# A change to a kernel

A Trainium2 kernel in raw Bass. Each change is traced through the code before it is run; then its result is given, and at the end why.

## The inputs

From the reference program:

~~~python
kernel_name = 'mk_gnn_resnorm_d4_gnn_r8_927f0b'
~~~

The reference program's inputs, by name, type and shape:

~~~text
x: float32 [12500, 64]
src: int32 [200000]
dst: int32 [200000]
edge_attr_64: float32 [200000, 64]
L0_gnn_W: float32 [64, 256]
L0_gnn_att_src: float32 [4, 64]
L0_gnn_att_dst: float32 [4, 64]
L0_gnn_bias: float32 [256]
L0_gnn_Wl: float32 [256, 64]
L0_gnn_bl: float32 [64]
L2_gnn_We_w: float32 [64, 64]
L2_gnn_We_b: float32 [64]
L2_gnn_eps: float32 [1, 1]
L2_gnn_W1: float32 [64, 128]
L2_gnn_b1: float32 [128]
L2_gnn_W2: float32 [128, 64]
L2_gnn_b2: float32 [64]
L3_gnn_Wl1: float32 [128, 64]
L3_gnn_bl1: float32 [128]
L3_gnn_Wr1: float32 [128, 64]
L3_gnn_Wl2: float32 [32, 128]
L3_gnn_bl2: float32 [32]
L3_gnn_Wr2: float32 [32, 128]
L3_gnn_Wl3: float32 [128, 32]
L3_gnn_bl3: float32 [128]
L3_gnn_Wr3: float32 [128, 32]
L3_gnn_Wl4: float32 [64, 128]
L3_gnn_bl4: float32 [64]
L3_gnn_Wr4: float32 [64, 128]
~~~

## The kernel

This version passes the check below. Parts that the changes do not touch are left out, as marked.

~~~python
import math
from contextlib import ExitStack
import concourse.bass as bass
from concourse import mybir
F32 = mybir.dt.float32
BF16 = mybir.dt.bfloat16
F16 = mybir.dt.float16
I16 = mybir.dt.int16
I32 = mybir.dt.int32
ALU = mybir.AluOpType
ACT = mybir.ActivationFunctionType
X_AXIS = mybir.AxisListType.X
P = 128
N_NODES = 12500
N_EDGES = 200000
D = 64
H = 4
HID = 128
LAT = 32
TILES = -(-N_NODES // P)
TAIL = N_NODES - (TILES - 1) * P
NPAD = TILES * P
C = 4
GE = P * C
SLOTS = 8
ROUNDS = -(-N_EDGES // (GE * SLOTS))
GROUPS = ROUNDS * SLOTS
FULL_GROUPS = N_EDGES // GE
EDGE_TAIL_P = (N_EDGES - FULL_GROUPS * GE) // C
TB = 7
BLOCKS = TILES // TB
HALF = TB * P // 2
NEG_SLOPE = 0.2
# ... lines 34 to 40 stand in the diff
STEPS = KT // TB
CHUNK = 8
CHUNKS = KT * P // CHUNK
PER_TILE = P // CHUNK
WIDE_ROW = TILES * CHUNK
COLS = GROUPS * C
# ... lines 47 to 52 stand in the diff
UNIT = (TILES + 1) * LAT
assert STEPS * TB == KT and 2 * STEPS == BLOCKS and sum(PIECES) == TILES and WIDE_ROW % 2 == 0
assert PAIRS * 2 * TB == TILES and SLOTS % 4 == 0 and SLOTS & (SLOTS - 1) == 0 and (N_EDGES - FULL_GROUPS * GE) % C == 0
class Chain:
    def __init__(self, eng, sem):
        self.eng, self.sem, self.base, self.it, self.per, self.n = eng, sem, 0, 0, 0, 0
# ... lines 59 to 61 left out
        self.it, self.per, self.n = it, per, 0
# ... lines 63 to 67 left out
        self.base, self.it, self.per, self.n = per, it, per, 0
# ... lines 69 to 71 left out
        self.it, self.per, self.n = 0, 0, 0
def build(nc, x, edge_attr, src_r, dst_r, dst_b, src_c, dst_c, w, out):
    ctx = ExitStack()
    with ctx:
        def sb(name, shape, dt=F32):
            return ctx.enter_context(nc.sbuf_tensor(name, shape, dt))
        def sem(name):
            return ctx.enter_context(nc.semaphore(name))
# ... lines 80 to 86 stand in the diff
            dict(name="sage4", parts=3, n=D, row=3 * D),
        ]
        slots_free = {parts: sem(f"slots_free_{parts}") for parts in (1, 3)}
        gathered = {parts: [sem(f"gathered_{parts}_{s}") for s in range(SLOTS)] for parts in (1, 3)}
        for ps in passes:
            dt = F32 if ps["parts"] == 1 else BF16
            ps["table"] = nc.dram_tensor(f"table_{ps['name']}", (NPAD, ps["row"]), dt, kind="Internal").ap()
            ps["table_tiles"] = ps["table"].rearrange("(t p) w -> p t w", p=P)
            ps["slots_free"], ps["gathered"] = slots_free[ps["parts"]], gathered[ps["parts"]]
            if ps["parts"] == 1:
                for key in ("first_hot", "first_agg", "first_acc", "rest_hot", "rest_agg", "rest_acc"):
                    ps[key] = sem(f"{key}_{ps['name']}")
# ... lines 99 to 106 stand in the diff
        step_sem = {key: sem(key) for key in step_users}
        def block_count(key, name, b):
            return b + (step_users[key].index(name) * BLOCKS + 1)
        tables_before, xp_before, stored = [], [], PAIRS
# ... lines 111 to 117 stand in the diff
        pair_hot, pair_agg, pair_acc = sem("pair_hot"), sem("pair_agg"), sem("pair_acc")
        piece_loaded = [sem(f"piece_loaded_{j}") for j in range(len(PIECES))]
# ... lines 120 to 128 left out
        rows_free, rows_cut, messages_ready = sem("rows_free"), sem("rows_cut"), sem("messages_ready")
        hot_in, hot_distance = sem("hot_in"), sem("hot_distance")
# ... lines 131 to 137 stand in the diff
        prep_t, span_in, span_red = sem("prep_t"), sem("span_in"), sem("span_red")
# ... lines 139 to 147 left out
        product_read = sem("product_read")
# ... lines 149 to 164 stand in the diff
        NODE = sb("NODE", [P, TILES])
# ... lines 166 to 168 left out
        IDENT = sb("IDENT", [P, P])
        ZEROS = sb("ZEROS", [P, GATW], BF16)
        ZERO = ZEROS[:, 0:P]
# ... lines 172 to 174 left out
        dstb = arena(2 * GE, dt=I32).rearrange("p (a e) -> p a e", a=2)
        gat_slots = arena(SLOTS * C * GAT_ROW)
# ... lines 177 to 179 left out
        onehot_h = [onehots[:, q, :].bitcast(BF16)[:, 0:C * P].rearrange("p (c v) -> p c v", c=C) for q in range(2)]
# ... lines 181 to 191 stand in the diff
        RING = arena(6272, dt=BF16, at=RING_AT).rearrange("p (b v) -> p b v", b=TILES)
        SRC16 = arena((COLS + ROUND_COLS) // 2, dt=I16, at=INDEX_AT)
        taken[0] = 0
        STAGE = arena(TILES * P, dt=BF16)
        MARKS = arena(8 * 512, dt=BF16)
        IOTA16 = arena(WIDE_ROW // 2, dt=F16)
# ... lines 198 to 216 left out
        TARGETS = sb("TARGETS", [P, STEPS + 1])
        INFO = sb("INFO", [P, 2], I32)
        GAINS = sb("GAINS", [P, STEPS], I32)
        rangev = sb("rangev", [P, 2 * H])
        WIDE = sb("WIDE", [P, 1], I32)
        big = sb("big", [P, TB * H * D])
# ... lines 223 to 230 stand in the diff
            slots = slots if ps["parts"] == 1 else slots.bitcast(BF16)
            ps["buf"] = slots.rearrange("p (s c w) -> p s c w", s=SLOTS, c=C)
            if k + 1 < len(passes) and passes[k + 1]["parts"] == 3:
                ps["rows"] = table_rows[:, 0:TB * passes[k + 1]["row"]].rearrange("p (t w) -> p t w", t=TB)
# ... lines 235 to 244 left out
        used = [0]
# ... lines 246 to 252 stand in the diff
        max_mask, max_ones, max_new = early(P, GE), early(P, P), early(P, H)
# ... lines 254 to 266 left out
        MST = sb("MST", [P, 2, D])
        CV = sb("CV", [P, D])
        Web = sb("Web", [P, D])
        epsb = sb("epsb", [P, 1])
# ... lines 271 to 290 left out
        ps_gat = ps_exp_all[:, 64:64 + TB * D]
        ps_exp = ps_exp_all[:, 0:C * 2 * H].rearrange("p (c k) -> p c k", c=C)
        def units(lo, cols):
            return ARENA[:, lo * UNIT:lo * UNIT + (TILES + 1) * cols].rearrange("p (t k) -> p t k", k=cols)
# ... lines 295 to 300 stand in the diff
            (att[:, 1, :], w["L0_gnn_att_dst"].rearrange("h d -> (h d)").partition_broadcast(D)),
# ... lines 302 to 323 left out
        def upper_halves(ap):
            dims = ["a", "b", "c", "d"][:len(ap.shape) - 1]
            lead = " ".join(dims[:-1] + [""]) if len(dims) > 1 else ""
            last = dims[-1]
# ... lines 328 to 331 left out
        def wide(eng):
            return eng.value_load(WIDE[0:1, 0:1], min_val=0, max_val=1)
        def settle(eng):
            eng.sem_inc(waits_passed, 1)
# ... lines 336 to 373 left out
        def cold_rounds(eng, turns, r0, cold_round):
            gain, share, base, first, upto = turns
# ... lines 376 to 379 left out
            first, upto = eng.snap(first, min_val=0, max_val=ROUNDS), eng.snap(upto, min_val=0, max_val=ROUNDS)
# ... lines 381 to 403 left out
        def _(sp):
            for dst, src in const_loads:
                sp.dma_start(dst, src).then_inc(loaded, 16)
            def feed(k):
                ps = passes[k]
                order = full_order[k]
                def load_dst(s, g):
                    sp.wait_ge(dstb_free, g + 1)
                    sp.dma_start(dstb[:, s % 2, :], dst_b[bass.ds(g, 1), :].rearrange("a e -> (a e)").partition_broadcast(P)).then_inc(dstb_loaded[s % 2], 16)
# ... lines 413 to 446 stand in the diff
                sp.dma_start(src_raw, src_c).then_inc(raw_loaded, 16)
# ... lines 448 to 451 left out
                sp.dma_start(RANGES[0:1, :], ranges.rearrange("p k -> (p k)").unsqueeze(0)).then_inc(ranges_loaded, 16)
# ... lines 453 to 470 left out
            def feed_dense(k):
                ps = passes[k]
                row, before = ps["row"], tables_before[k - 1]
                half = len(PIECES) // 2
                if ps["name"] == "dev":
                    sp.wait_ge(build_over, 1)
                    for q in range(2):
# ... lines 478 to 480 left out
                        sp.dma_start(XP_flat[:, :], ps["nodes"][:, q * SRC_HALF * row:(q + 1) * SRC_HALF * row]).then_inc(xp_loaded, 16)
# ... lines 482 to 487 left out
                per = 2 if passes[k - 1]["name"] in STORING else 1
                def load_nodes(e, c):
# ... lines 490 to 502 stand in the diff
            with sp.Fori(0, PAIRS) as b:
# ... lines 504 to 522 left out
        def _(pool):
# ... lines 524 to 532 left out
            pool.iota(big[:, 0:GROUPS], [[1, GROUPS]], base=0, channel_multiplier=0, allow_small_or_imprecise_dtypes=True).then_inc(group_numbers, 1)
# ... lines 534 to 550 left out
            def gather_all(k):
                ps, order = passes[k], full_order[k]
                pool.wait_ge(table_done, 16 * tables_before[k])
                with pool.Fori(0, ROUNDS) as i:
                    for s in range(SLOTS):
                        pool.wait_ge(ps["slots_free"], i * SLOTS + (order * GROUPS + s + 1))
                        pool.wait_ge(idx_loaded[s], i * 16 + (order * ROUNDS * 16 + 16))
                        settle(pool)
                        gather(ps, s)
            def gather_cold(k):
                ps = passes[k]
                pool.wait_ge(table_done, 16 * tables_before[k])
                with pool.Fori(0, pool.value_load(INFO[0:1, 1:2], min_val=1, max_val=ROUNDS)) as i:
                    for s in range(SLOTS):
                        pool.reg_add(taken_slots, taken_slots, 1)
                        pool.wait_ge(ps["slots_free"], pool.snap(taken_slots, min_val=1, max_val=8 * GROUPS))
# ... lines 567 to 590 left out
        def node_tensor(pe, k, b):
# ... lines 592 to 596 left out
            if ps["name"] == "gat":
                for j in range(2 * TB):
                    last = pe.transpose(ps_turn[:, j * P:(j + 1) * P], big[:, j * P:(j + 1) * P], IDENT[:, :])
# ... lines 600 to 602 left out
            for j in range(TB):
                last = pe.transpose(ps_turn[0:kdim, j * P:(j + 1) * P], big[:, j * kdim:(j + 1) * kdim], IDENT[:, :])
# ... lines 605 to 609 left out
            for q in range(2):
                last = pe.matmul(ps_hid[:, 512 * q:512 * q + HALF], wa[:, :], bigT[0:kdim, q * HALF:(q + 1) * HALF], start=True, stop=True)
            last.then_inc(step_sem["hidden"], 1)
            pe.wait_ge(step_sem["relued"], block_count("relued", ps["name"], b))
            for j in range(TB):
                last = pe.matmul(ps_out[:, j * m:(j + 1) * m], hid[:, j * P:(j + 1) * P], wb[:, :], start=True, stop=True)
            last.then_inc(step_sem["product"], 1)
        def gat_product(pe, b):
            pe.wait_ge(step_sem["copied"], block_count("copied", "gat", b))
# ... lines 619 to 621 left out
            for j in range(TB):
                for q in range(2):
                    last = pe.matmul(ps_gat[:, j * D:(j + 1) * D], bigT[:, (2 * j + q) * P:(2 * j + q + 1) * P], MST[:, q, :],
                                     start=(q == 0), stop=(q == 1))
            last.then_inc(step_sem["product"], 1)
        @block.tensor
        def _(pe):
# ... lines 629 to 644 left out
            for k in range(2):
                last = pe.matmul(ps_agg[:, 0:D], biasb[:, k, :], Wl[:, k, :], start=(k == 0), stop=(k == 1))
            last.then_inc(prep_t, 1)
# ... lines 648 to 650 left out
            with pe.Fori(0, PAIRS) as b:
                pe.wait_ge(score_in, b + 1)
                settle(pe)
                for q in range(2):
                    for j in range(TB):
                        last = pe.transpose(ps_turn[0:D, q * 1024 + j * P:q * 1024 + (j + 1) * P],
                                            big[:, (q * TB + j) * D:(q * TB + j + 1) * D], IDENT[:, :])
                    last.then_inc(score_t, 1)
                for q in range(2):
                    pe.wait_ge(score_c, b * 2 + (q + 1))
                    for j in range(q * TB, (q + 1) * TB):
                        last = pe.matmul(ps_out[:, j * 2 * H:(j + 1) * 2 * H], bigT[0:D, j * P:(j + 1) * P], Wa[:, :], start=True, stop=True)
                last.then_inc(score_mm, 1)
# ... lines 664 to 666 left out
            def pass_tensor(k):
                ps = passes[k]
                gat = ps["name"] == "gat"
                n, parts, buf = ps["n"], ps["parts"], ps["buf"]
                hots = [onehot[0], onehot[1], onehot_rest] if parts == 1 else [onehot_h[0], onehot_h[1], onehot_rest_h]
                def aggregate(hot, s, done):
                    sums = ps_sums[hot]
                    if gat:
# ... lines 675 to 681 stand in the diff
                        for q in range(parts):
                            if gat:
                                lhs, rhs = hots[hot][:, c, :], msg[:, s % 2, c, :]
                            elif parts == 1:
# ... lines 686 to 692 stand in the diff
                    count = pe.snap(rest, min_val=1, max_val=GROUPS * TILES)
# ... lines 694 to 705 left out
                def expand(g, lo, hi):
# ... lines 707 to 709 left out
                    with pe.Fori(lo, hi) as t:
# ... lines 711 to 713 left out
                        for c in range(C):
                            for q in range(3):
                                last = pe.matmul(ps_exp[:, c, :], nodehot[:, c * P:(c + 1) * P],
                                                 VALS[:, bass.ds(t, 1), q, :].rearrange("p a k -> p (a k)"),
                                                 start=False, stop=False)
                        last.then_inc(expand_done, 1)
                    pe.matmul(ps_exp_all[:, 0:C * 2 * H], ZERO[:, :], ZERO[:, 0:C * 2 * H],
                              start=False, stop=True).then_inc(expand_open, 1)
                def one_round(i):
                    for s in range(SLOTS):
                        g = i * SLOTS + s
                        load_spans(pe, spans, s, g)
                        last = (s - 1) % SLOTS, *last_span(pe, spans, s)
# ... lines 727 to 729 left out
                        further_tiles(*last)
                        if gat:
                            fill(6)
                            pe.wait_ge(messages_ready, g * 2 + 2)
                            settle(pe)
                            pe.wait_ge(ps["first_hot"], g + 2)
# ... lines 736 to 744 stand in the diff
                            pe.wait_ge(ps["first_acc"], g + 1)
# ... lines 746 to 749 left out
                pe.wait_ge(pass_open, full_order[k] + 1)
# ... lines 751 to 756 left out
                def dense(b, late=None):
# ... lines 758 to 760 left out
                    if gat:
                        pe.wait_ge(step_sem["copied"], block_count("copied", "gat", b))
# ... lines 763 to 768 left out
            def build_tensor():
# ... lines 770 to 774 left out
                def count(c, marks, opens, closes):
                    for q in range(2):
                        at = (c % 2) * 1024 + q * 512
                        last = pe.matmul(ps_turn[:, at:at + WIDE_ROW // 2], marks[:, 0:P], marks[:, P + q * (WIDE_ROW // 2):P + (q + 1) * (WIDE_ROW // 2)],
                                         start=opens, stop=closes)
                    return last
                with pe.Fori(0, CHUNKS // 4) as i:
                    pe.reg_load(bounds, RANGES[0:1, bass.ds(i * 8, 8)])
                    for c in range(4):
                        pairs = pe.snap(bounds[2 * c + 1], min_val=0, max_val=COLS // 2)
                        at = (c % 2) * 2048
# ... lines 786 to 801 left out
                        count(c, MARKS[:, at + 1024:at + 2048], False, True).then_inc(chunk_done, 1)
# ... lines 803 to 805 left out
            def dense_unit(k, t, u, srcs):
                ps = passes[k]
                n = 3 * ps["n"]
                XP = XP_flat[:, 0:srcs * n].rearrange("p (b w) -> p b w", b=srcs)
                for half in range(2):
# ... lines 811 to 813 left out
                    for j in pieces:
                        pe.wait_ge(piece_loaded[j], u * 16 + (16 * pieces_before(k, j) + 16))
                        settle(pe)
                        for b in range(PIECE_AT[j], PIECE_AT[j] + PIECES[j]):
                            last = pe.matmul(ps_dense[half][:, 0:n], RING[:, b, :], XP[:, b, :],
                                             start=(b == PIECE_AT[pieces[0]]), stop=(j == pieces[-1] and b == PIECE_AT[j] + PIECES[j] - 1))
                        last.then_inc(piece_used[j], 1)
            def pass_dense(k):
                ps = passes[k]
                n, buf, row = ps["n"], ps["buf"], ps["row"]
                dev = ps["name"] == "dev"
                def cold_round(r):
                    pe.reg_add(arrived, arrived, 16 * C)
                    for s in range(SLOTS):
                        lo, hi = load_four(pe, spans, s, r * SLOTS + s)
# ... lines 829 to 874 left out
            with pe.If(wide(pe) > 0):
                with pe.Fori(0, GROUPS) as g:
                    pe.wait_ge(max_diag, g + 1)
                    for h in range(H):
                        last = pe.matmul(ps_turn[:, h * GE:(h + 1) * GE], max_ones, max_diags[:, h, :, :].rearrange("p c v -> p (c v)"),
# ... lines 880 to 892 left out
        def _(act):
# ... lines 894 to 900 left out
            act.activation(WSELF[:, :, :], WSELF[:, :, :], ACT.Exp).then_inc(self_exp, 1)
# ... lines 902 to 914 left out
            def node_scalar(k, b, blk):
# ... lines 916 to 932 left out
                act.wait_ge(rows_ready[k + 1], b + 1)
                if name == "sage4":
                    act.dma_start(out[bass.ds(blk * (TB * P), TB * P), :].rearrange("(t p) d -> p t d", p=P),
                                  X[:, bass.ds(blk * TB, TB), :]).then_inc(out_done, 16)
# ... lines 937 to 939 left out
                if name in STORING:
                    source, cols = ps["rows"], nxt["row"] // 3
                    act.wait_ge(table_done, b * 32 + tables_before[k] * 16)
                    settle(act)
                    for q in range(3):
                        act.activation(source[:, :, q * cols:(q + 1) * cols],
                                       upper_halves(parts_of(TB * cols)[q]).rearrange("p (t k) -> p t k", t=TB), ACT.Copy).then_inc(rows_cut, 1)
                    act.wait_ge(rows_cut, b * 3 + (STORING.index(name) * BLOCKS * 3 + 3))
                    act.sem_inc(rows_free, 1)
                    act.dma_start(nxt["nodes"][:, bass.ds(blk * (TB * nxt["row"]), TB * nxt["row"])], source.rearrange("p t w -> p (t w)")).then_inc(table_done, 16)
                act.dma_start(nxt["table_tiles"][:, bass.ds(blk * TB, TB), :], source).then_inc(table_done, 16)
            def build_scalar():
                stage = act.alloc_register("act_stage")
                act.reg_mov(stage, 0)
                with act.Fori(0, KT) as t:
# ... lines 955 to 957 left out
                    for c in range(PER_TILE):
                        act.wait_ge(chunk_done, t * PER_TILE + (c + 3))
                        settle(act)
                        sums = ps_turn[:, (c % 2) * 1024:(c % 2) * 1024 + 1024].rearrange("p (q k) -> p q k", q=2)[:, :, 0:WIDE_ROW // 2]
                        act.activation(to[:, :, c * CHUNK:(c + 1) * CHUNK].rearrange("p (q b) v -> p q b v", q=2),
                                       sums.rearrange("p q (b v) -> p q b v", v=CHUNK), ACT.Copy).then_inc(chunk_read, 1)
                    act.reg_alu(stage, stage, TILES * P, ALU.bitwise_xor)
            def gat_copy(b, late):
# ... lines 966 to 971 stand in the diff
                    build_scalar()
                elif passes[k]["parts"] == 1:
                    with act.Fori(0, BLOCKS) as b:
                        node_scalar(k, b, b)
                elif passes[k]["name"] == "dev":
                    with act.Fori(0, STEPS) as b:
# ... lines 978 to 984 left out
            act.wait_ge(out_done, 16 * BLOCKS)
        def same(dst, src):
            return nc.vector.tensor_scalar(dst, src, 1.0, None, ALU.mult)
        def node_vector(ve, step, k, split, b, blk):
            ps = passes[k]
            name, acc = ps["name"], acc_of[k]
            def blocked(ap):
                return ap[:, bass.ds(blk * TB, TB), :]
            def view(buf, cols):
                return buf.rearrange("p (t k) -> p t k", t=TB) if cols is None else buf[:, 0:TB * cols].rearrange("p (t k) -> p t k", t=TB)
            def bcast(ap, cols):
                return ap.unsqueeze(2).broadcast_to([P, TB, cols])
            def row(ap, cols=D):
# ... lines 998 to 1012 left out
            def store_parts(cols):
                v = parts_of(TB * cols)
                for q in range(2):
                    step(ve.tensor_tensor(v[q + 1], v[q], upper_halves(v[q]), ALU.subtract))
                ve.sem_inc(rows_ready[k + 1], 1)
            if name in STORING:
                if name != "gat":
                    ve.wait_ge(rows_free, b + (STORING.index(name) * BLOCKS + 2))
            y = view(tmp[:, 0, :], D)
            a = blocked(acc)
# ... lines 1023 to 1030 stand in the diff
                if not isinstance(b, int):
                    ve.wait_ge(step_sem["turned"], block_count("turned", "gat", b) + 1)
                    settle(ve)
                step(same(both[:, :, 0:D], xb))
                step(ve.tensor_tensor(both[:, :, D:2 * D], xb, xb, ALU.mult))
                store_parts(2 * D)
            if name == "dev":
# ... lines 1038 to 1049 left out
                ve.sem_inc(dev_in, 1)
                ve.wait_ge(dev_out, b + 1)
# ... lines 1052 to 1065 stand in the diff
                step(ve.tensor_tensor(y, y, row(b2[:, :]), ALU.add))
                layer_norm(b, y, xb)
                step(same(view(big, D), xb))
                store_parts(D)
            if name == "sage1":
                stack = view(big, 2 * D)
# ... lines 1072 to 1087 left out
            if name == "sage3":
                stack = view(big, 2 * LAT)
# ... lines 1090 to 1097 left out
            if name == "sage4":
# ... lines 1099 to 1102 left out
                ve.sem_inc(rows_ready[k + 1], 1)
        def gat_normalise(ve, step, b):
# ... lines 1105 to 1107 left out
            step(same(deg, a[:, :, GATW - 1]))
            step(ve.tensor_scalar(small[:, 5, 0:TB], deg, 1.0, None, ALU.max))
            step(ve.reciprocal(small[:, 5, 0:TB], small[:, 5, 0:TB]))
            step(same(rdeg, small[:, 5, 0:TB]))
# ... lines 1112 to 1118 stand in the diff
        @block.vector
        def _(ve):
# ... lines 1121 to 1229 left out
            with ve.If(wide(ve) > 0):
# ... lines 1231 to 1233 left out
                same(TOP, a_src).then_inc(max_step[3], 1)
                ve.wait_ge(max_step[3], 2)
                ve.sem_inc(max_free, 1)
                with ve.Fori(0, GROUPS) as g:
                    load_span(ve, spans[0], g)
                    lo, hi = span(ve, spans[0])
                    ve.wait_ge(max_gathered, g * (16 * C) + 16 * C)
                    settle(ve)
                    ve.tensor_tensor(max_diags, IDENT[:, :].unsqueeze(1).unsqueeze(1).broadcast_to([P, H, C, P]),
                                     slot.unsqueeze(3).broadcast_to([P, H, C, P]), ALU.mult).then_inc(max_diag, 1)
                    ve.wait_ge(max_spread, g + 1)
                    settle(ve)
                    with ve.Fori(lo, hi) as t:
# ... lines 1247 to 1250 left out
                        ve.tensor_tensor(max_vals, ps_turn[:, :].rearrange("p (h e) -> p h e", h=H),
                                         max_mask.unsqueeze(1).broadcast_to([P, H, GE]), ALU.add).then_inc(max_step[1], 1)
# ... lines 1253 to 1255 left out
                        ve.tensor_tensor(TOP[:, bass.ds(t, 1), :], TOP[:, bass.ds(t, 1), :], max_new.unsqueeze(1), ALU.max).then_inc(max_step[3], 1)
# ... lines 1257 to 1278 left out
            ve.sem_inc(slots_free[1], SLOTS - 1)
# ... lines 1280 to 1286 stand in the diff
                gat = name == "gat"
                acc = acc_of[k]
                oh = [*onehot, onehot_rest] if ps["parts"] == 1 else [*onehot_h, onehot_rest_h]
                def hot(q, cols, t):
                    return ve.scalar_tensor_tensor(oh[q], DST[:, bass.ds(cols, C)].unsqueeze(2).broadcast_to([P, C, P]),
# ... lines 1292 to 1296 left out
                def rest_begin(g, lo, hi):
                    with ve.If(lo + 1 < hi):
                        hot(2, g * C, nc.s_assert_within(lo + 1, 1, TILES - 1, skip_runtime_bounds_check_because="lo + 1 < hi")).then_inc(ps["rest_hot"], 1)
                def sum_last(s, g, lo, hi, frees=True):
# ... lines 1301 to 1303 left out
                    add(lo, (s - 1) % 2).then_inc(ps["first_acc"], 1)
                    with ve.If(lo + 1 < hi):
                        with ve.Fori(lo + 1, hi) as t:
# ... lines 1307 to 1312 left out
                            with ve.If(t + 1 < hi):
                                hot(2, g * C, nc.s_assert_within(t + 1, 1, TILES - 1, skip_runtime_bounds_check_because="t + 1 < hi")).then_inc(ps["rest_hot"], 1)
                    if frees:
                        ve.sem_inc(ps["slots_free"], 1)
# ... lines 1317 to 1323 left out
                def one_round(i):
                    for s in range(SLOTS):
                        g = i * SLOTS + s
                        load_spans(ve, spans, s, g)
                        lo, _ = this_span(ve, spans, s)
                        if not gat:
                            hot(s % 2, g * C + C, lo).then_inc(ps["first_hot"], 1)
# ... lines 1331 to 1337 left out
                        ve.tensor_tensor(lg[:, 0, :, :], ps_exp[:, :, 0:H], buf[:, s, :, D:D + H], ALU.add).then_inc(score_sum, 1)
                        ve.tensor_scalar(dst_in[:, s % 2, :], DST[:, bass.ds(g * C + C, C)], TBASE[:, bass.ds(lo, 1)], None, ALU.subtract).then_inc(hot_in, 1)
# ... lines 1340 to 1343 left out
                        rest_begin(g, *last_span(ve, spans, s))
# ... lines 1345 to 1351 stand in the diff
                        settle(ve)
# ... lines 1353 to 1357 left out
                def finish():
                    rest_begin(GROUPS, *span(ve, spans[3]))
                    sum_last(0, GROUPS, *span(ve, spans[3]), frees=False)
# ... lines 1361 to 1370 stand in the diff
                for reg, value in ((rest, 0), (spans[3][0], 0), (spans[3][1], 1)):
                    ve.reg_mov(reg, value)
                if gat:
                    ve.reg_mov(spread, 1)
                    ve.wait_ge(score_rows_free, PAIRS + 1)
# ... lines 1376 to 1383 stand in the diff
                if gat:
                    load_span(ve, spans[0], 0)
                    spread_dst(0, 0, *span(ve, spans[0]))
                per = node_steps[name]
# ... lines 1388 to 1400 left out
            def build_vector():
# ... lines 1402 to 1459 left out
                def mark_tiles(first, upto):
                    with ve.Fori(first * PER_TILE // 4, upto * PER_TILE // 4) as i:
                        ve.reg_load(bounds, RANGES[0:1, bass.ds(i * 8, 8)])
                        for c in range(4):
                            lo, pairs = ve.snap(bounds[2 * c], min_val=0, max_val=COLS - 1), ve.snap(bounds[2 * c + 1], min_val=0, max_val=COLS // 2)
                            at = (c % 2) * 2048
# ... lines 1466 to 1514 left out
            def pass_dense(k):
                ps = passes[k]
# ... lines 1517 to 1522 stand in the diff
                    ve.tensor_copy(idx[:, s, :], SRC16[:, bass.ds(g * C, C)]).then_inc(ps["slots_free"], 1)
                def hot(cols, t):
                    ring = onehot_ring[:, bass.ds(ve.snap(turn, min_val=0, max_val=1024), GE)].rearrange("p (c v) -> p c v", c=C)
                    return ve.scalar_tensor_tensor(ring, DST[:, bass.ds(cols, C)].unsqueeze(2).broadcast_to([P, C, P]),
                                                   TBASE[:, bass.ds(t, 1)], COL[:, :].unsqueeze(1).broadcast_to([P, C, P]),
# ... lines 1528 to 1531 left out
                def cold_round(r):
                    for s in range(SLOTS):
                        g = r * SLOTS + s
                        lo, hi = load_four(ve, spans, s, g)
# ... lines 1536 to 1558 left out
                def take_dense(t, u, half):
# ... lines 1560 to 1567 left out
                    ve.scalar_tensor_tensor(a, DSUM[:, half, 0:n].unsqueeze(1), FLAG[:, 0:1], a, ALU.mult, ALU.add).then_inc(dense_added, 1)
# ... lines 1569 to 1642 left out
~~~

## The check

Each version is built for the chip and then run in the instruction-level simulator with its race detector on. The run must end, and the outputs must be finite and agree with the reference within bounds. A version can fail by a data race, a semaphore race, a deadlock, NaN or inf, wrong values, a read of memory that it has not written, or a refusal by the build. The simulator fills memory that was never written with NaN and refuses most reads of bytes that still belong to an earlier tile.

## Change 1, to the kernel above

~~~diff
--- before.py
+++ after.py
@@ -34,7 +34,8 @@
 SCORE_RANGE = 16.0
 FAR = -3e38
 LN_EPS = 1e-5
-GATW = H * D + H + 1
+MSGW = H * D + D
+GATW = MSGW + H + 1
 GAT_ROW = D + H
 PAIRS = BLOCKS // 2
 KT = 49
@@ -47,6 +48,7 @@
 ROUND_COLS = SLOTS * C
 TURN_SHARE = (1 << 16) // TB + 1
 AHEAD = 5
+ARENA_COLS = 34114
 PIECES = [14, 14, 14, 7] * 2
 PIECE_AT = [sum(PIECES[:j]) for j in range(len(PIECES))]
 SRC_HALF = TILES // 2
@@ -80,7 +82,7 @@
         passes = [
             dict(name="gat", parts=1, n=GATW, row=GAT_ROW),
             dict(name="dev", parts=3, n=2 * D, row=6 * D),
-            dict(name="gine", parts=1, n=2 * D, row=D),
+            dict(name="gine", parts=3, n=D, row=3 * D),
             dict(name="sage1", parts=3, n=D, row=3 * D),
             dict(name="sage2", parts=3, n=LAT, row=3 * LAT),
             dict(name="sage3", parts=3, n=LAT, row=3 * LAT),
@@ -99,8 +101,9 @@
             else:
                 ps["nodes"] = nc.dram_tensor(f"nodes_{ps['name']}", (P, TILES * ps["row"]), BF16, kind="Internal").ap()
         counts = nc.dram_tensor("counts", (KT, P, TILES * P), BF16, kind="Internal").ap()
+        edge_sums = nc.dram_tensor("edge_sums", (P, TILES * D), F32, kind="Internal").ap()
         ranges = nc.dram_tensor("ranges", (P, TB * 2), I32, kind="Internal").ap()
-        STORING = ["gat", "gine", "sage1", "sage2", "sage3"]
+        STORING = ["gat", "dev", "gine", "sage1", "sage2", "sage3"]
         mlp, norm = ["gine", "sage1", "sage3"], ["gat", "dev", "gine", "sage4"]
         step_users = {"stack_ready": ["gat"] + mlp, "turned": ["gat"] + mlp, "copied": ["gat"] + mlp, "hidden": mlp,
                       "relued": mlp, "product": ["gat"] + mlp, "var_ready": norm, "std_ready": norm}
@@ -111,7 +114,7 @@
         for k, ps in enumerate(passes):
             tables_before.append(stored)
             stored += BLOCKS * (2 if ps["name"] in STORING else 1)
-        xp_loads = [0, 2, 0, BLOCKS, BLOCKS, BLOCKS, BLOCKS]
+        xp_loads = [0, 2, BLOCKS, BLOCKS, BLOCKS, BLOCKS, BLOCKS]
         full_order = {k: i for i, k in enumerate(k for k, ps in enumerate(passes) if ps["parts"] == 1)}
         xp_before = [sum(xp_loads[:k]) for k in range(len(passes))]
         table_done = sem("table_done")
@@ -131,7 +134,8 @@
         score_sum, score_leaky, weight_rest = sem("score_sum"), sem("score_leaky"), sem("weight_rest")
         dstb_free = sem("dstb_free")
         dstb_loaded = [sem(f"dstb_loaded_{s}") for s in range(2)]
-        edges_loaded = [sem(f"edges_loaded_{s}") for s in range(SLOTS)]
+        edges_loaded = [sem(f"edges_loaded_{s}") for s in range(2)]
+        edges_stored, edge_sums_open, edge_sums_loaded, x_again = sem("edges_stored"), sem("edge_sums_open"), sem("edge_sums_loaded"), sem("x_again")
         nodehot_ready, expand_done, expand_open = sem("nodehot_ready"), sem("expand_done"), sem("expand_open")
         logit_ready, weight_ready = sem("logit_ready"), sem("weight_ready")
         dst_loaded, loaded, consts_ready, x_loaded = sem("dst_loaded"), sem("loaded"), sem("consts_ready"), sem("x_loaded")
@@ -149,16 +153,18 @@
         dev_in, dev_out = sem("dev_in"), sem("dev_out")
         pass_open = sem("pass_open")
         rows_ready = [None] + [sem(f"rows_ready_{k}") for k in range(1, len(passes) + 1)]
-        X = sb("X", [P, TILES, D])
-        ARENA = sb("ARENA", [P, 33602])
+        BIG = sb("ARENA", [P, TILES * D + ARENA_COLS])
+        X = BIG[:, 0:TILES * D].rearrange("p (t d) -> p t d", d=D)
+        ARENA = BIG[:, TILES * D:]
         taken = [0]
         def arena(cols, shape=None, dt=F32, at=None):
             if at is None:
                 at, taken[0] = taken[0], taken[0] + cols
-            assert at + cols <= 33602
+            assert at + cols <= ARENA_COLS
             ap = ARENA[:, at:at + cols]
             return ap if dt is F32 else ap.bitcast(dt)
-        ACC = arena(TILES * GATW)
+        ACC = BIG[:, 0:TILES * GATW]
+        taken[0] = TILES * (GATW - D)
         DEG = sb("DEG", [P, TILES])
         RDEG = sb("RDEG", [P, TILES])
         DST = sb("DST", [P, (GROUPS + 1) * C])
@@ -181,11 +187,13 @@
         ONE = sb("ONE", [P, 1])
         dst_in = sb("dst_in", [P, 2, C])
         nodehot = arena(GE // 2, dt=BF16)
-        msg = arena(2 * C * H * D).rearrange("p (a c k) -> p a c k", a=2, c=C)
+        msg = arena(2 * C * MSGW).rearrange("p (a c k) -> p a c k", a=2, c=C)
         wparts = arena(2 * C * 3 * (H + 1)).rearrange("p (a c q h) -> p a c q h", a=2, c=C, q=3)
         lg = arena(3 * C * H).rearrange("p (a c h) -> p a c h", a=3, c=C)
         VALS = arena(TILES * 3 * H, dt=BF16).rearrange("p (t q k) -> p t q k", t=TILES, q=3)
-        ASRC = arena(TILES * 2 * H).rearrange("p (t k) -> p t k", t=TILES)
+        ASRC_flat = arena(TILES * 2 * H)
+        ASRC = ASRC_flat.rearrange("p (t k) -> p t k", t=TILES)
+        X_AGAIN = ASRC_flat[:, 0:TB * D].rearrange("p (t d) -> p t d", d=D)
         WSELF = arena(TILES * H).rearrange("p (t h) -> p t h", t=TILES)
         XP_AT, RING_AT, SLOTS_AT, INDEX_AT = 4 * UNIT, 4 * UNIT + 9408, 4 * UNIT + 9408 + 6272, 4 * UNIT + 9408 + 6272 + 4096
         XP_flat = arena(9408, dt=BF16, at=XP_AT)
@@ -223,8 +231,7 @@
         dst_i = big[:, 0:GROUPS * C].bitcast(I32)
         bigT = sb("bigT", [P, TB * H * D])
         for k, ps in enumerate(passes):
-            wide = {"gine": 2 * D}.get(ps["name"], ps["row"])
-            n_buf = SLOTS * C * wide // (1 if ps["parts"] == 1 else 2)
+            n_buf = SLOTS * C * ps["row"] // (1 if ps["parts"] == 1 else 2)
             at = RING_AT + 3136 if ps["name"] == "dev" else SLOTS_AT
             slots = gat_slots if k == 0 else arena(n_buf, at=at)
             assert k == 0 or at + n_buf <= INDEX_AT
@@ -246,7 +253,7 @@
         def early(rows, cols):
             at = used[0]
             used[0] += cols
-            return ACC[0:rows, at:at + cols]
+            return ARENA[0:rows, at:at + cols]
         TOP = early(P, TILES * H).rearrange("p (t h) -> p t h", t=TILES)
         max_diags = early(P, H * GE).rearrange("p (h c v) -> p h c v", h=H, c=C)
         max_vals = early(P, H * GE).rearrange("p (h e) -> p h e", h=H)
@@ -295,6 +302,7 @@
         acc_of = [ACC[:, :].rearrange("p (t k) -> p t k", k=GATW)] + [
             units({"dev": 0, "gine": 0, "sage1": 0, "sage2": 3, "sage3": 1, "sage4": 0}[ps["name"]], ps["n"]) for ps in passes[1:]]
         Q2, Z, Q4 = units(2, LAT), units(0, LAT), units(2, D)
+        EDGE_SUMS = ARENA[:, 2 * UNIT:2 * UNIT + TILES * D]
         const_loads = [
             (W[:, :], w["L0_gnn_W"]),
             (att[:, 0, :], w["L0_gnn_att_src"].rearrange("h d -> (h d)").partition_broadcast(D)),
@@ -413,34 +421,28 @@
                 def load_idx(s, g):
                     sp.wait_ge(ps["slots_free"], g + (order * GROUPS + 1))
                     sp.dma_start(idx[:, s % SLOTS, :], src_r[:, bass.ds(g * C, C)]).then_inc(idx_loaded[s % SLOTS], 16)
-                def one(i, s, edges):
-                    g = i * SLOTS + s
-                    load_idx(s, g)
-                    if ps["name"] == "gine":
-                        if not edges:
-                            sp.sem_inc(edges_loaded[s], 16)
-                        else:
-                            sp.dma_start(ps["buf"][0:edges, s, :, D:2 * D],
-                                         edge_attr[bass.ds(g * GE, edges * C), :].rearrange("(p c) d -> p c d", c=C)).then_inc(edges_loaded[s], 16)
-                if ps["name"] == "gat":
-                    load_dst(0, 0)
-                    for s in range(AHEAD):
-                        load_idx(s, s)
-                    with sp.Fori(0, ROUNDS - 1) as i:
-                        for s in range(SLOTS):
-                            load_idx(s + AHEAD, i * SLOTS + (s + AHEAD))
-                            load_dst(s + 1, i * SLOTS + (s + 1))
+                def load_edges(s, g, rows):
+                    if not rows:
+                        sp.sem_inc(edges_loaded[s % 2], 16)
+                        return
+                    sp.wait_ge(ps["slots_free"], g + (SLOTS - 1))
+                    sp.dma_start(msg[0:rows, s % 2, :, H * D:MSGW],
+                                 edge_attr[bass.ds(g * GE, rows * C), :].rearrange("(p c) d -> p c d", c=C)).then_inc(edges_loaded[s % 2], 16)
+                load_dst(0, 0)
+                for s in range(AHEAD):
+                    load_idx(s, s)
+                sp.wait_ge(pass_open, 1)
+                with sp.Fori(0, ROUNDS - 1) as i:
                     for s in range(SLOTS):
-                        if s + AHEAD < SLOTS:
-                            load_idx(s + AHEAD, (ROUNDS - 1) * SLOTS + s + AHEAD)
-                        load_dst(s + 1, (ROUNDS - 1) * SLOTS + s + 1)
-                else:
-                    with sp.Fori(0, ROUNDS - 1) as i:
-                        for s in range(SLOTS):
-                            one(i, s, P)
-                    for s in range(SLOTS):
-                        g = (ROUNDS - 1) * SLOTS + s
-                        one(ROUNDS - 1, s, P if g < FULL_GROUPS else EDGE_TAIL_P if g == FULL_GROUPS else 0)
+                        load_idx(s + AHEAD, i * SLOTS + (s + AHEAD))
+                        load_dst(s + 1, i * SLOTS + (s + 1))
+                        load_edges(s, i * SLOTS + s, P)
+                for s in range(SLOTS):
+                    g = (ROUNDS - 1) * SLOTS + s
+                    if s + AHEAD < SLOTS:
+                        load_idx(s + AHEAD, g + AHEAD)
+                    load_dst(s + 1, g + 1)
+                    load_edges(s, g, P if g < FULL_GROUPS else EDGE_TAIL_P if g == FULL_GROUPS else 0)
             def build_sync(sp):
                 sp.wait_ge(arena_open, 1)
                 sp.dma_start(dst_raw, dst_c).then_inc(raw_loaded, 16)
@@ -490,13 +492,19 @@
                     sp.wait_ge(table_done, e * (16 * per) + 16 * (before + per))
                     settle(sp)
                     sp.dma_start(XP_flat[:, bass.ds(c * (TB * row), TB * row)], ps["nodes"][:, bass.ds(c * (TB * row), TB * row)]).then_inc(xp_loaded, 16)
-                if passes[k - 1]["parts"] == 1:
-                    with sp.Fori(0, BLOCKS) as b:
-                        load_nodes(b, b)
+                if passes[k - 1]["name"] == "dev":
+                    with sp.Fori(0, STEPS) as b:
+                        load_nodes(b, b + STEPS)
+                    with sp.Fori(0, STEPS) as b:
+                        load_nodes(b + STEPS, b)
                 else:
                     with sp.Fori(0, STEPS) as b:
                         load_nodes(b * 2, b)
                         load_nodes(b * 2 + 1, b + STEPS)
+                if ps["name"] == "gine":
+                    sp.wait_ge(edge_sums_open, 1)
+                    sp.wait_ge(edges_stored, 16 * BLOCKS)
+                    sp.dma_start(EDGE_SUMS, edge_sums).then_inc(edge_sums_loaded, 16)
                 with sp.Fori(1, KT) as t:
                     for j in range(len(PIECES)):
                         load_piece(j, t, pieces_before(k, j))(PIECE_AT[j])
@@ -675,7 +683,7 @@
                         upper = upper_halves([*(onehots[:, q, :] for q in range(2)), onehot_rest_flat][hot])
                         for c in range(C):
                             for q in range(3):
-                                pe.matmul(sums[:, H * D:H * D + (H if q else H + 1)], upper[:, c * P:(c + 1) * P],
+                                pe.matmul(sums[:, MSGW:MSGW + (H if q else H + 1)], upper[:, c * P:(c + 1) * P],
                                           upper_halves(wparts[:, s % 2, c, q, 0:H if q else H + 1]),
                                           start=(c == 0 and q == 0), stop=(c == C - 1 and q == 2))
                     for c in range(C):
@@ -686,7 +694,7 @@
                                 lhs, rhs = hots[hot][:, c, :], buf[:, s, c, 0:n]
                             else:
                                 lhs, rhs = hots[hot][:, c, :], buf[:, s, c, q * n:(q + 1) * n]
-                            last = pe.matmul(sums[:, 0:H * D if gat else n], lhs, rhs, start=(c == 0 and q == 0), stop=(c == C - 1 and q == parts - 1))
+                            last = pe.matmul(sums[:, 0:MSGW if gat else n], lhs, rhs, start=(c == 0 and q == 0), stop=(c == C - 1 and q == parts - 1))
                     last.then_inc(done, 1)
                 def further_tile(prev):
                     pe.reg_add(rest, rest, 1)
@@ -736,9 +744,8 @@
                         else:
                             pe.wait_ge(ps["gathered"][s], i * (16 * C) + (full_order[k] * ROUNDS + 1) * 16 * C)
                         settle(pe)
-                        if ps["name"] == "gine":
-                            pe.wait_ge(edges_loaded[s], i * 16 + 16)
-                            settle(pe)
+                        pe.wait_ge(edges_loaded[s % 2], i * (SLOTS // 2 * 16) + (16 * (s // 2) + 16))
+                        settle(pe)
                         if not gat:
                             pe.wait_ge(ps["first_hot"], g + 1)
                             settle(pe)
@@ -966,6 +973,9 @@
                 late()
                 act.wait_ge(step_sem["turned"], block_count("turned", "gat", b))
                 act.activation(bigT[:, :], ps_turn[:, 0:TB * H * D], ACT.Copy).then_inc(step_sem["copied"], 1)
+                act.dma_start(edge_sums[:, bass.ds(b * (TB * D), TB * D)].rearrange("p (t d) -> p t d", d=D),
+                              acc_of[0][:, bass.ds(b * TB, TB), H * D:MSGW]).then_inc(edges_stored, 16)
+                act.dma_start(X_AGAIN, x[bass.ds(b * (TB * P), TB * P), :].rearrange("(t p) d -> p t d", p=P)).then_inc(x_again, 16)
             for k in range(len(passes)):
                 if k == 0:
                     sweep(act, one_round, lambda: None, gat_copy, lambda b: node_scalar(0, b, b))
@@ -1023,8 +1033,10 @@
             xb = blocked(X)
             if name == "gat":
                 ve.wait_ge(step_sem["product"], block_count("product", ps["name"], b))
-                step(ve.tensor_tensor(y, view(ps_gat, D), xb, ALU.add))
+                ve.wait_ge(x_again, b * 16 + 16)
+                step(ve.tensor_tensor(y, view(ps_gat, D), X_AGAIN, ALU.add))
                 ve.sem_inc(product_read, 1)
+                ve.wait_ge(edges_stored, b * 16 + 16)
                 step(ve.tensor_tensor(y, y, row(CV[:, :]), ALU.add))
                 layer_norm(b, y, xb)
                 both = view(big, 2 * D)
@@ -1052,14 +1064,16 @@
                 step(ve.tensor_tensor(v, v, y, ALU.mult))
                 step(ve.tensor_tensor(y, v, xb, ALU.add))
                 layer_norm(b, y, xb)
-                ve.sem_inc(rows_ready[k + 1], 1)
+                step(same(view(big, D), xb))
+                store_parts(D)
             if name == "gine":
                 stack = view(big, 2 * D)
                 u = view(tmp[:, 2, :], D)
                 step(ve.tensor_tensor(u, row(Web[:, :]), bcast(DEG[:, bass.ds(blk * TB, TB)], D), ALU.mult))
                 step(ve.tensor_tensor(u, u, a[:, :, 0:D], ALU.add))
                 step(ve.scalar_tensor_tensor(stack[:, :, 0:D], xb, epsb[:, :], u, ALU.mult, ALU.add))
-                step(same(stack[:, :, D:2 * D], a[:, :, D:2 * D]))
+                ve.wait_ge(edge_sums_loaded, 16)
+                step(same(stack[:, :, D:2 * D], blocked(EDGE_SUMS.rearrange("p (t d) -> p t d", d=D))))
                 ve.sem_inc(step_sem["stack_ready"], 1)
                 ve.wait_ge(step_sem["product"], block_count("product", ps["name"], b))
                 step(ve.tensor_tensor(y, view(ps_out, D), xb, ALU.add))
@@ -1112,7 +1126,7 @@
             sums = a[:, :, 0:H * D].rearrange("p t (h d) -> p t h d", h=H)
             b4 = big[:, :].rearrange("p (t h d) -> p t h d", t=TB, h=H)
             dd = small[:, 6, 0:TB * H].rearrange("p (t h) -> p t h", t=TB)
-            step(ve.tensor_scalar(dd, a[:, :, H * D:H * D + H], 1e-16, None, ALU.add))
+            step(ve.tensor_scalar(dd, a[:, :, MSGW:MSGW + H], 1e-16, None, ALU.add))
             step(ve.reciprocal(dd, dd))
             step(ve.tensor_tensor(b4, sums, dd.unsqueeze(3).broadcast_to([P, TB, H, D]), ALU.mult))
             ve.sem_inc(step_sem["stack_ready"], 1)
@@ -1280,7 +1294,7 @@
             ve.sem_inc(rows_free, 2)
             ve.sem_inc(product_read, 1)
             ve.sem_inc(dstb_free, 2)
-            node_steps = {"gat": 7, "dev": 19, "gine": 17, "sage1": 6, "sage2": 5, "sage3": 6, "sage4": 11}
+            node_steps = {"gat": 7, "dev": 22, "gine": 17, "sage1": 6, "sage2": 5, "sage3": 6, "sage4": 11}
             def pass_vector(k):
                 ps = passes[k]
                 name, n, buf = ps["name"], ps["n"], ps["buf"]
@@ -1345,7 +1359,7 @@
                         spread_dst(i, s + 1, *next_span(ve, spans, s))
                         ve.wait_ge(weight_ready, g + 1)
                         ve.tensor_tensor(weights[1], weights[0], upper_halves(weights[0]), ALU.subtract).then_inc(weight_rest, 1)
-                        ve.tensor_tensor(msg[:, s % 2, :, :].rearrange("p c (h d) -> p c h d", h=H),
+                        ve.tensor_tensor(msg[:, s % 2, :, 0:H * D].rearrange("p c (h d) -> p c h d", h=H),
                                          buf[:, s, :, 0:D].unsqueeze(2).broadcast_to([P, C, H, D]),
                                          weights[0].unsqueeze(3).broadcast_to([P, C, H, D]), ALU.mult).then_inc(messages_ready, 1)
                         ve.wait_ge(ps["first_acc"], g + 1)
@@ -1361,10 +1375,15 @@
                     ve.wait_ge(ps["first_acc"], GROUPS + 2)
                     settle(ve)
                 if gat:
-                    step(ve.tensor_tensor(acc[:, :, 0:H * D].rearrange("p t (h d) -> p t h d", h=H),
-                                          X[:, :, :].unsqueeze(2).broadcast_to([P, TILES, H, D]),
-                                          WSELF[:, :, :].unsqueeze(3).broadcast_to([P, TILES, H, D]), ALU.mult))
-                    step(ve.tensor_copy(acc[:, :, H * D:H * D + H], WSELF[:, :, :]))
+                    first = big[:, 0:D].unsqueeze(1)
+                    step(same(first, X[:, 0:1, :]))
+                    for lo, hi, own in ((20, TILES, X[:, 20:TILES, :]), (4, 20, X[:, 4:20, :]), (1, 4, X[:, 1:4, :]), (0, 1, first)):
+                        assert lo * GATW >= min(hi, 20) * D or lo == 0
+                        step(ve.tensor_tensor(acc[:, lo:hi, 0:H * D].rearrange("p t (h d) -> p t h d", h=H),
+                                              own.unsqueeze(2).broadcast_to([P, hi - lo, H, D]),
+                                              WSELF[:, lo:hi, :].unsqueeze(3).broadcast_to([P, hi - lo, H, D]), ALU.mult))
+                    step(ve.memset(acc[:, :, H * D:MSGW], 0.0))
+                    step(ve.tensor_copy(acc[:, :, MSGW:MSGW + H], WSELF[:, :, :]))
                     step(ve.memset(acc[:, :, GATW - 1:GATW], 0.0))
                 else:
                     step(ve.memset(acc, 0.0))
@@ -1376,8 +1395,6 @@
                     settle(ve)
                     ve.sem_inc(logit_ready, 1)
                     ve.sem_inc(ps["first_hot"], 1)
-                if name == "gine":
-                    step(ve.tensor_scalar(epsb[:, :], epsb[:, :], 1.0, None, ALU.add))
                 ve.sem_inc(ps["first_acc"], 1)
                 ve.sem_inc(ps["rest_acc"], 1)
                 ve.sem_inc(pass_open, 1)
@@ -1517,6 +1534,9 @@
                 name, n, acc = ps["name"], ps["n"], acc_of[k]
                 per = node_steps[name]
                 step(ve.memset(acc, 0.0))
+                if name == "gine":
+                    step(ve.tensor_scalar(epsb[:, :], epsb[:, :], 1.0, None, ALU.add))
+                    ve.sem_inc(edge_sums_open, 1)
                 r0 = ve.value_load(INFO[0:1, 0:1], min_val=0, max_val=ROUNDS - 1)
                 begin_turns(ve, turns)
                 def take_indices(s, g):
~~~

### Trace

1. Hunks in order.
 - MSGW=320, GATW=325 and ARENA_COLS=34114 are set. gine becomes parts=3, n=64.
 - A DRAM `edge_sums` tensor is added, dev joins STORING, and xp_loads changes.
 - `edges_loaded` shrinks from 8 to 2 semaphores. `edges_stored`, `edge_sums_open`, `edge_sums_loaded` and `x_again` are new.
 - X, ACC and ARENA become views of one BIG tensor. msg widens, X_AGAIN lies on ASRC, and `early` moves to ARENA.
 - EDGE_SUMS is placed at 2*UNIT.
 - SP gets a new `load_edges`, and `feed_dense` covers gine.
 - PE widens its matmuls and waits on `edges_loaded[s % 2]`.
 - ACT stores edge sums and reloads x. VE uses both, stores dev rows, and initialises ACC in pieces.

2. Space. Old X plus ARENA is 6272+33602=39874 columns. New BIG is 6272+34114=40386 columns, 2048 B more per partition. msg grows by 2*4*64=512 columns, exactly 34114-33602. `taken[0]` = 98*261 = 25578, the old ACC size. ACC needs 98*325=31850=6272+25578, so it ends where the next arena item begins. In PSUM, 325 fp32 is 1300 B, inside one 2 KiB bank. ZEROS grows by 128 B.

3. Does ACC initialisation destroy X too early? The pieces write from column 20*325=6500 (X ends at 6272), then 4*325=1300 (needs ≥20*64=1280), then 325 (needs ≥256), then tile 0 from the copy in `big`. Each wraps a `step`, and every later source lies below the earlier writes. This closes.

4. `early` buffers: they formerly began at ACC column 0, and now begin at ARENA column 0. The region up to 25578 is covered by ACC, initialised later. X is not touched.

5. Matmul groups for gat: the wparts matmuls write from column 320, start on their first. The message matmuls write 0:320 with another start. On trn2 that start clears bits for the whole bank, but the first group is already complete and its data remains. The same split existed at 256.

6. gine data. UNIT=99*32=3168, EDGE_SUMS spans 6336..12608, and XP_AT is 12672. gine acc is units(0,64), 0..6336, so they are disjoint. The dev acc reaches 12672, but SP waits `edge_sums_open`, raised after VE has reached gine. VE waits `edge_sums_loaded` 16 before the read.

7. dev steps: one `same` plus two `step` calls in `store_parts(D)` give 19+3=22, matching `"dev": 22`. The dev load order of nodes is STEPS..13, then 0..6. The ACT table stores use 32 per block, matched by `per` = 2. The dev body's block order is partly left out.

8. X written over ACC in the gat node phase. X block b covers 448b..448b+448, ACC block b starts at 2275b, so writes fall only in consumed blocks. The store of block b must have landed: `ve.wait_ge(edges_stored, b * 16 + 16)` stands before `layer_norm(b, y, xb)`. This rests on block b+1's increments not filling the count, taken up in step 12.

9. Edge loads, first trips. slots_free starts at SLOTS-1=7 and rises once at each VE iteration, where `sum_last` finishes group g-1. After iteration g-1 it is 7+g. `load_edges(g)` waits g+7, so group g-2, the former user of msg[g%2], is finished. For g=0 the wait is 7 and `pass_open` is up. Deadlock? `load_dst(g+1)` sits behind load_edges(g-1), needing iteration g-2; VE iteration g needs that dst. It moves.

10. PE thresholds. For g=8i+s the wait is 64i+16*(s//2)+16. At g=0: 16. At g=2: 32. At g=9: 80, the fifth odd group. At g=391 (i=48, s=7): 3072+48+16=3136, or 16*196. Counts match. For full loads, the DMA of g+2 starts only after iteration g+1, whose `sum_last` needs PE's sums of g, so two loads never share a semaphore in flight.

11. Last round. FULL_GROUPS=390, GROUPS=392, EDGE_TAIL_P=(200000-199680)/4=80. Group 391 has rows=0, and the code does `sp.sem_inc(edges_loaded[s % 2], 16)` then `return`, before the `slots_free` wait. What orders this increment?
 - At s=7 there is no `load_idx`. `load_dst(8, 392)` waits dstb_free 393; with the initial 2, and one release per spread group (the release line is left out), this is met once group 390 is spread.
 - The previous `load_edges(390)` waits 397, meaning iteration 389 is done, whose `sum_last` covers group 388.
 - Neither shows PE past its wait for group 389 on edges_loaded[1], threshold 3072+32+16=3120.
 - DMA 389 was issued after slots_free 396, iteration 388, and nothing on SP waits for its completion. VE iteration 389 multiplies only columns 0:256 of msg and never needs it.
 So edges_loaded[1] may stand at 3104 with DMA 389 in flight, and the plain increment can lift it to 3120. PE's wait for 389 is then met by group 391's increment. DMA completion is not tied to later issue on the same queue. Two unordered increments can meet one wait. Stale group-387 attributes could be summed.

12. X_AGAIN has one buffer. ACT issues its load of b+1 after `turned` of b+1. VE's `ve.wait_ge(step_sem["turned"], ... + 1)` inside node b shows normalise(b+1) precedes node b. If ACT runs gat_copy(b+1) before node_scalar(b), the load is not ordered after VE's read of block b, and x_again and edges_stored mix two loads. The body of `sweep` is left out, so this stays possible, not shown.

13. `x[bass.ds(b * (TB * P), TB * P), :]` reaches row 12544 at b=13. Whether x is padded stands in unprinted lines; `out` is written with the same extent.

14. Weighing: the printed lines of step 11 leave group 391's increment unordered with PE's wait for group 389, and it comes in the edge rounds. The forecast is a semaphore race on edges_loaded[1]; a data race on X_AGAIN is second. Left-out dstb_free or sweep lines could weaken either.

Verdict before the run: it fails with a semaphore race (chance of passing: 30 in 100).

### Result

The version failed with a semaphore race.

~~~text
SemaphoreRace: SP (I-367) increments semaphore 194:edges_loaded_1 from 3120 to 3136 and is not ordered after PE (I-3524)'s wait for it >= 3120, which can be met by SP (I-360) (incremented it to 3120) and also by this update: on hardware the wait may pass after either.
~~~

## Trying a fix

Step 11 found this fault. SP (I-367) is group 391's plain increment to 3136, SP (I-360) is group 389's load reaching 3120, and PE (I-3524) is group 389's wait. The empty branch needs the `slots_free` wait that real loads already have.

~~~diff
--- before.py
+++ after.py
@@ -423,8 +423,8 @@
                     sp.dma_start(idx[:, s % SLOTS, :], src_r[:, bass.ds(g * C, C)]).then_inc(idx_loaded[s % SLOTS], 16)
                 def load_edges(s, g, rows):
+                    sp.wait_ge(ps["slots_free"], g + (SLOTS - 1))
                     if not rows:
                         sp.sem_inc(edges_loaded[s % 2], 16)
                         return
-                    sp.wait_ge(ps["slots_free"], g + (SLOTS - 1))
                     sp.dma_start(msg[0:rows, s % 2, :, H * D:MSGW],
                                  edge_attr[bass.ds(g * GE, rows * C), :].rearrange("(p c) d -> p c d", c=C)).then_inc(edges_loaded[s % 2], 16)
~~~

For group 391 the wait is 398, reached after VE iteration 390, whose `sum_last` needs PE's sums of group 389. The increment then follows PE's wait for 3120. Iteration 390 needs nothing from group 391, so no deadlock is expected, and the counts stay the same. The unseen order of `sweep` around `X_AGAIN` and the new dev row stores remain the main risks. Chance of passing: 62 in 100.

The patched version passed the check.

The run confirms that the moved wait cures the race; it was not run on a chip. It gives up only the early increment for the empty group. The forecast's "Iteration 390 needs nothing from group 391" is false: `spread_dst(i, s + 1, *next_span(ve, spans, s))` there needs group 391's dst. SP issues that load before `load_edges` of group 390, so the new wait does not block it.

## Why change 1 failed

The deciding rule is that an increment which a `>=` wait did not count, but which can also meet it, must be ordered after that wait, or after the increments that the wait counted. The message reports a breach of it. The old kernel gave group 391 `edges_loaded[7]`, and `load_idx` first waited until group 383, that semaphore's previous user, was summed.

A chip could be harmed. SP does not wait for group 389's DMA, and "DMA: Bandwidth & Descriptors" of the Trainium skill warns that a shared count can fill before earlier data has landed. PE could then sum group 387's attributes.

The trace in hindsight. The forecast was right. Step 11 decided it, and its counts of `slots_free` and `edges_loaded[1]` recount correctly. Steps 9 and 10 supplied the true base: 7+g after iteration g-1, and 16\*196 = 3136.

Step 11's `dstb_free` release and step 12's order inside `sweep` rested on left-out lines. The patched version still has step 12's single X_AGAIN and step 13's read of x up to row 12544. Its pass settles both for the simulator only.

To carry over. When per-slot semaphores are merged into fewer and one path replaces a DMA with a plain increment, check that this path also waits until the consumer has passed its wait for the previous use of that semaphore, or until the increments which that wait counts have arrived.
